# A change to a kernel

A Trainium2 kernel in raw Bass. Each change is traced through the code before it is run; then its result is given, and at the end why.

## The inputs

From the reference program:

~~~python
kernel_name = 'mk_vit_tower_cls_d2_tok_img1024_r4_85823e'
~~~

The reference program's inputs, by name, type and shape:

~~~text
x: float32 [8, 256, 64, 2]
cls_tok: float32 [1, 1, 256]
L0_tok_log_dt: float32 [256]
L0_tok_inv_A_real: float32 [256, 64]
L0_tok_A_imag: float32 [256, 64]
L0_tok_B_ri: float32 [256, 64, 2]
L0_attn_W_qkv: float32 [256, 768]
L0_attn_b_qkv: float32 [768]
L0_attn_W_proj: float32 [256, 256]
L0_attn_b_proj: float32 [256]
L0_ffn_Wr: float32 [256, 8]
L0_ffn_W1: float32 [8, 256, 384]
L0_ffn_W2: float32 [8, 384, 256]
L0_ffn_W3: float32 [8, 256, 384]
L1_attn_in_proj_w: float32 [768, 256]
L1_attn_in_proj_b: float32 [768]
L1_attn_out_proj_w: float32 [256, 256]
L1_attn_out_proj_b: float32 [256]
L1_attn_Qp_w: float32 [64, 256]
L1_attn_Qp_b: float32 [64]
L1_attn_Kp_w: float32 [64, 256]
L1_attn_Kp_b: float32 [64]
L1_attn_Vp_w: float32 [256, 256]
L1_attn_Vp_b: float32 [256]
L1_attn_lam: float32 []
L1_attn_ff1_w: float32 [1024, 256]
L1_attn_ff1_b: float32 [1024]
L1_attn_ff2_w: float32 [256, 1024]
L1_attn_ff2_b: float32 [256]
L1_attn_ln1_g: float32 [256]
L1_attn_ln1_b: float32 [256]
L1_attn_ln2_g: float32 [256]
L1_attn_ln2_b: float32 [256]
L1_ffn_w_gate: float32 [704, 256]
L1_ffn_w_up: float32 [704, 256]
L1_ffn_w_down: float32 [256, 704]
~~~

## The kernel

This version passes the check below. Parts that the changes do not touch are left out, as marked.

~~~python
import math
from contextlib import ExitStack
import concourse.bass as bass
from concourse import mybir
ALU = mybir.AluOpType
ACT = mybir.ActivationFunctionType
AX = mybir.AxisListType
F32 = mybir.dt.float32
I32 = mybir.dt.int32
U32 = mybir.dt.uint32
ds = bass.ds
P = 128
# ... lines 13 to 24 left out
        self.base, self.before, self.n = 0, 0, 0
    def begin(self):
        self.before, self.n = self.base + self.n, 0
# ... lines 28 to 445 left out
def banded_attention(nc, mem, w, d, loads, sem, sb, pb):
# ... lines 447 to 457 left out
    S = sb("ba_s", [P, 2, 2, TOK])
# ... lines 459 to 475 left out
    names = ("xn_ready", "x_ps", "xt_ready", "xc_ready", "q_ps", "k_ps", "qk_sb", "v_ps", "v_sb", "s_ps",
# ... lines 477 to 482 left out
    with nc.Block() as block:
# ... lines 484 to 595 left out
        def _(dve):
# ... lines 597 to 614 left out
            def values(u):
                dve.wait_ge(z["v_ps"], u + 1)
                tt(v[:, ds(u, 1), :, :] if not isinstance(u, int) else v[:, u],
                   ps[:, VB, :].rearrange("p (c d) -> p c d", c=2), bc(w["bv"][:, :], 1, 2), ALU.add
                   ).then_inc(z["v_sb"], 1)
# ... lines 620 to 643 left out
            def body(u, p, first, more):
# ... lines 645 to 654 left out
                if more:
                    values(u + 1)
# ... lines 657 to 668 left out
            values(0)
# ... lines 670 to 700 left out
        def _(pe):
# ... lines 702 to 725 left out
            def values(u, p):
                for t in range(2):
                    for k in range(KC):
                        last = nc.tensor.matmul(ps[:, VB, t * SEQ:(t + 1) * SEQ], xT[:, p, k, 1 + t * P:1 + (t + 1) * P],
                                                w["qkv"][:, k, 2 * SEQ:3 * SEQ],
                                                start=(k == 0), stop=(k == KC - 1))
                last.then_inc(z["v_ps"], 1)
# ... lines 733 to 800 left out
            def body(u, p, first, more):
# ... lines 802 to 814 left out
                values(u + 1, 1 - p)
# ... lines 816 to 823 left out
            values(0, 0)
# ... lines 825 to 882 left out
    before = sb("ex_before", [P, P])
# ... lines 884 to 1336 left out
def fused_attention(nc, mem, w, d, loads, sem, sb, pb):
# ... lines 1338 to 1412 left out
    names = ("norm_ready", "pst", "vst", "vtop", "vfin", "ast", "sig_ready", "w_ready", "wo_ready", "sbo_ps", "sbo_ready", "const_ready",
             "xnc_ready", "xct_ps", "xct_sb", "vc_ps", "vc_ready", "vc_out", "vc_in", "v2c_in", "xn_ready", "zb_ready", "x_ps", "x_taken",
             "q_ps", "q_taken", "k_ps", "k_taken", "qh_ready", "kh_ready", "ql_ready", "kl_ready", "blk_ready", "vblk_ready",
             "q_out", "k_out", "q_in", "k_in", "q2_ps", "q2_taken", "v_ps", "va_taken", "v2_taken", "v2_out", "cq_ps", "mc_ready",
# ... lines 1417 to 1444 left out
    with nc.Block() as block:
        @block.sync
        def _(sp):
# ... lines 1448 to 1491 left out
            def values_out(u, p):
                sp.wait_ge(z["v2_taken"], 2 * u + 2)
# ... lines 1494 to 1661 left out
                pool.wait_ge(z["nmh_ready"], 2 * u + k + 1)
                g.tensor_tensor(nms[:, :, k, 1], nm[:, :, group(k)], nms[:, :, k, 0], ALU.subtract
                                ).then_inc(z["nms_ready"], 1)
            def body(u, p, first, more, two, three):
                if more:
                    base(u + 1)
                    low_parts(u + 1, 1 - p)
                    class_blocks(u + 1, 1 - p)
                if not first:
                    shared_context(u - 1, 1 - p)
                share_weights(u, 0)
                if more:
                    class_values(u + 1, 1 - p)
                share_weights(u, 1)
                if two:
                    deviations(u + 2)
                if three:
                    routed_rows(u + 3)
                if more:
                    low_maxima(u + 1, 0)
                    low_maxima(u + 1, 1)
            low_parts(0, 0)
            class_blocks(0, 0)
            pool.wait_ge(z["sbo_ready"], 1)
            base(0)
            pool.wait_ge(z["xnc_ready"], 1)
            step(g.memset(zt[:, CLS, :], 0.0))
            step(g.tensor_tensor(zt[0:BATCH, CLS, :], xnc[0:BATCH, :], sbo[0:BATCH, :], ALU.add))
            step(g.memset(vblk[:, :, :, :], 0.0))
            step(g.tensor_copy(vblk[0:NH, 0, :, DH], ident[0:NH, 0:NH]))
            step(g.tensor_copy(vblk[0:NH, 1, :, DH], ident[0:NH, 0:NH]))
            deviations(1)
            routed_rows(2)
            low_maxima(0, 0)
            low_maxima(0, 1)
            class_values(0, 0)
            staged(pool, body)
            shared_context(BATCH - 1, 1)
        @block.scalar
        def _(act):
            cp = nc.scalar.activation
            cp(sg[:, 1:2], w["lam"][:, :], ACT.Exp, scale=-1.0).then_inc(z["ast"], 1)
            act.wait_ge(z["normc_ready"], 1)
            normalised(nc, mem, h, CLS, xnc[:, :]).then_inc(z["xnc_ready"], 1)
            def rows(u):
                if not isinstance(u, int) or u:
                    act.wait_ge(z["zb_ready"], u)
                    act.wait_ge(z["x_ps"], u)
                act.wait_ge(z["norm_ready"], u + 1)
                for t in range(2):
                    last = cp(xn[:, t, :], h[:, ds(2 * u + t, 1), :].rearrange("p o n -> p (o n)"), ACT.Identity, bias=dev[:, 1, t:t + 1],
                              scale=dev[:, 0, t:t + 1])
                last.then_inc(z["xn_ready"], 1)
            def turned_rows(u):
                act.wait_ge(z["x_ps"], u + 1)
                cp(xT[:, :, 0:1], xTc[:, :, ds(u, 1)], ACT.Copy)
                cp(xT[:, :, 1:TOK], ps[:, FB, :].rearrange("p (k t) -> p k t", k=KC), ACT.Copy).then_inc(z["x_taken"], 1)
            def queries(u, p):
                if not isinstance(u, int) or u >= 2:
                    act.wait_ge(z["ql_ready"], u - 1)
                    act.wait_ge(z["blk_ready"], 2 * u - 2)
                    act.wait_ge(z["ck_ps"], u - 1)
                for c in range(KC):
                    act.wait_ge(z["q_ps"], KC * u + c + 1)
                    cp(qf[:, p, c, :], ps[:, SB + c, 0:TOK], ACT.Identity, bias=w["bqk"][:, c:c + 1], scale=0.25
                       ).then_inc(z["q_taken"], 1)
            def keys(u):
                if not isinstance(u, int) or u:
                    act.wait_ge(z["kl_ready"], u)
                    act.wait_ge(z["blk_ready"], 2 * u)
                for c in range(KC):
                    act.wait_ge(z["k_ps"], KC * u + c + 1)
                    cp(kf[:, c, :], ps[:, SB + 2 + c, 0:TOK], ACT.Identity, bias=w["bqk"][:, KC + c:KC + c + 1]
                       ).then_inc(z["k_taken"], 1)
            def sparse_operands(u):
                act.wait_ge(z["q2_ps"], 2 * u + 1)
                cp(q2[0:R, :], ps[0:R, SB, 0:TOK], ACT.Identity, bias=w["bq2"][:, 0:1], scale=0.125
                   ).then_inc(z["q2_taken"], 1)
                act.wait_ge(z["q2_ps"], 2 * u + 2)
                cp(k2[0:R, :], ps[0:R, SB + 1, 0:TOK], ACT.Identity, bias=w["bq2"][:, 1:2]).then_inc(z["q2_taken"], 1)
            def values(u, p, t):
                if t == 0 and (not isinstance(u, int) or u >= 2):
                    act.wait_ge(z["quad_ps"], QUADS * (u - 1))
                act.wait_ge(z["v_ps"], 2 * u + t + 1)
                cp(v[:, p, t, :, 0:DH], ps[:, FB, 0:SEQ].rearrange("p (h d) -> p h d", h=NH), ACT.Copy
                   ).then_inc(z["va_taken"], 1)
            def class_probs(u, p):
                act.wait_ge(z["mc_ready"], u + 1)
                if not isinstance(u, int) or u:
                    act.wait_ge(z["pt_ps"], u)
                cp(pc[:, :], ps[0:NH, SB, 0:TOK], ACT.Exp, bias=nmc[:, 0:1]).then_inc(z["pc_ready"], 1)
                if not isinstance(u, int) or u:
                    act.wait_ge(z["s2row_out"], 16 * u)
                cp(s2row[:, :], ps[0:1, SB + 1, 0:TOK], ACT.Copy).then_inc(z["s2row_ready"], 1)
                act.wait_ge(z["pc_ready"], u + 1)
                if not isinstance(u, int) or u >= 2:
                    act.wait_ge(z["quad_ps"], QUADS * (u - 1))
                cp(e0T[0:NH, p, SEQ:TOK], pc[:, 0:1], ACT.Copy).then_inc(z["e0_ready"], 1)
            def turned_class_probs(u, p):
                act.wait_ge(z["pt_ps"], u + 1)
                cp(pcT[:, p, :, :], ps[:, FB, 0:2 * NH].rearrange("p (c h) -> p c h", c=2), ACT.Copy
                   ).then_inc(z["pt_taken"], 1)
            def turned_maxima(u, k):
                act.wait_ge(z["mt_ps"], 2 * u + k + 1)
                if not isinstance(u, int) or u:
                    act.wait_ge(z["m_in"], 16 * (2 * u + k - 1))
                cp(mT[:, k, :], ps[0:NH, FB, 0:SEQ], ACT.Copy).then_inc(z["mt_taken"], 1)
            def class_keys(u, p):
                act.wait_ge(z["ck_ps"], u + 1)
                cp(e0T[0:NH, p, 0:SEQ], ps[0:NH, FB, 0:SEQ], ACT.Exp).then_inc(z["e0_ready"], 1)
            def probs(u, j):
                act.wait_ge(z["st_ps"], N * u + j + 1)
                if not (isinstance(u, int) and u == 0 and j < 8):
                    act.wait_ge(z["quad_ps"], QUADS * u + j // 4 - 1)
                cp(eT[:, j % 8, :], ps[:, ST + j % 2, :], ACT.Exp).then_inc(z["e_ready"], 1)
            def take_quad(u, p, c):
                act.wait_ge(z["quad_ps"], QUADS * u + c + 1)
                if c == 0 and (not isinstance(u, int) or u >= 2):
                    act.wait_ge(z["proj_ps"], u - 1)
                    act.wait_ge(z["cc_ready"], u - 1)
                cp(cx[:, p, c, 0:TOK], ps[:, CB, 0:TOK], ACT.Copy).then_inc(z["cx_taken"], 1)
            def sparse_probs(u):
                if not isinstance(u, int) or u:
                    act.wait_ge(z["wk_done"], 2 * u)
                act.wait_ge(z["m2_ready"], u + 1)
                for t in range(2):
                    last = cp(E2[:, t, 0:TOK], ps[:, ST + t, 0:TOK], ACT.Exp, bias=nm2[:, t:t + 1],
                              accum_out=sums2[:, t:t + 1])
                last.then_inc(z["e2_ready"], 1)
            def class_row_probs():
                act.wait_ge(z["m2c_ready"], 1)
                cp(E2c[:, 0:TOK], s2c[:, :], ACT.Exp, bias=nm2c[:, 0:1], accum_out=sums2c[:, 0:1]
                   ).then_inc(z["e2c_ready"], 1)
            def turned_weights(u):
                act.wait_ge(z["wt_ps"], u + 1)
                if not isinstance(u, int) or u:
                    act.wait_ge(z["proj_ps"], u)
                cp(wT[:, :, :], ps[:, FB, :].rearrange("p (c q) -> p c q", c=2), ACT.Copy).then_inc(z["wt_taken"], 1)
            def turned_class_weights(u):
                act.wait_ge(z["wc_ps"], u + 1)
                cp(wTc[0:1, :], ps[0:1, FB, 0:2 * P], ACT.Copy).then_inc(z["wc_taken"], 1)
            def body(u, p, first, more, two, three):
                probs(u, 0)
                if more:
                    queries(u + 1, 1 - p)
                    keys(u + 1)
                probs(u, 1)
                turned_maxima(u, 1)
                probs(u, 2)
                probs(u, 3)
                class_keys(u, p)
                probs(u, 4)
                if more:
                    sparse_operands(u + 1)
                probs(u, 5)
                take_quad(u, p, 0)
                probs(u, 6)
                probs(u, 7)
                probs(u, 8)
                probs(u, 9)
                take_quad(u, p, 1)
                if more:
                    class_probs(u + 1, 1 - p)
                probs(u, 10)
                if more:
                    values(u + 1, 1 - p, 0)
                else:
# ... lines 1829 to 1832 left out
                if more:
                    values(u + 1, 1 - p, 1)
# ... lines 1835 to 1860 left out
            values(0, 0, 0)
            values(0, 0, 1)
# ... lines 1863 to 1871 left out
        def _(dve):
            tt, ts, stt = nc.vector.tensor_tensor, nc.vector.tensor_scalar, nc.vector.scalar_tensor_tensor
            s = Steps(dve, z["vst"])
            s(nc.vector.memset(rep[:, LAST:8], -1.0))
            s(nc.vector.memset(E2[:, :, TOK:W5], -1.0))
            s(nc.vector.memset(cx[:, :, :, TOK:TOKP], 1.0))
            s(nc.vector.memset(q2[R:P, :], 0.0))
            s(nc.vector.memset(k2[R:P, :], 0.0))
            s(nc.vector.memset(v2c[:, :, :], 0.0))
            s(nc.vector.memset(wTc[:, :], 0.0))
            s(nc.vector.memset(e0T[:, :, :], 0.0))
            s.wait()
            dve.sem_inc(z["const_ready"], 1)
            s(nc.vector.memset(ks[ROWS:P, :, :].bitcast(F32), 1.0))
            dve.wait_ge(z["ast"], 1)
            s(ts(sg[:, 0:1], sg[:, 1:2], 1.0, None, ALU.add))
            s.wait()
            s(nc.vector.reciprocal(sg[:, 0:1], sg[:, 0:1]))
            s.wait()
            s(ts(sg[:, 1:2], sg[:, 0:1], -1.0, 1.0, ALU.mult, ALU.add))
            s.wait()
            dve.sem_inc(z["sig_ready"], 1)
            def mix_class():
                rows = slice(0, BATCH)
                dve.wait_ge(z["got_c"], 32)
                for a in range(2):
                    s(stt(h[rows, CLS, :], xn[rows, a, :], share[rows, a, CLS:TILES], h[rows, CLS, :], ALU.mult, ALU.add))
                    s.wait()
                s(nc.vector.bn_stats(mem["bn"][:, CLS, :], h[:, CLS, :]))
                s.wait()
                nc.vector.bn_aggr(mem["mv"][:, CLS, :], mem["bn"][:, CLS, :]).then_inc(z["mixed"], 1)
            def mix(u, part):
                if part == 0:
                    mx.unit(u)
                    dve.wait_ge(z["got_in"], 64 * (u + 1))
                elif part == 2:
                    if not isinstance(u, int) or u:
                        dve.wait_ge(z["norm_ready"], u)
                    mx.wait()
                    dve.sem_inc(z["dve_go"], 1)
                    for t in range(2):
                        mx(nc.vector.bn_stats(bs[:, t, :], h[:, ds(2 * u + t, 1), :]))
                    return
                mx.wait()
                if part == 3:
                    dve.sem_inc(z["dve_go"], 1)
                    for t in range(2):
                        last = nc.vector.bn_aggr(av[:, t, :], bs[:, t, :])
                    last.then_inc(z["mixed"], 1)
                    mx.end()
                    return
                for t in range(2):
                    tile = ds(2 * u + t, 1)
                    mx(stt(h[:, tile, :], got[:, t, part, :].unsqueeze(1), share[:, part, tile], h[:, tile, :], ALU.mult,
                           ALU.add))
            def mix_all(u):
                for part in range(4):
                    mix(u, part)
            mx = Steps(dve, z["vcomb"], 6)
            mix_class()
            mix_all(0)
            s(nc.vector.memset(v[:, :, :, :, DH:STRIP], 0.0))
            s(nc.vector.memset(qs[ROWS:P, :, :].bitcast(F32), 0.0))
            s.wait()
            s(nc.vector.memset(v[:, :, :, :, DH:DH + 1], 1.0))
            s(nc.vector.memset(ks[0:ROWS, :, LONG:LONG + 1].bitcast(F32), 0.0))
            s.wait()
            dve.sem_inc(z["const_ready"], 1)
            TOP_STEPS = 2 * (2 * ROUNDS + 1) + 2 * 5
            st = Steps(dve, z["vtop"], TOP_STEPS)
            def high_queries(u, p):
                if not isinstance(u, int) or u:
                    dve.wait_ge(z["q_out"], 64 * u)
                dve.wait_ge(z["q_taken"], KC * (u + 1))
                high_part(nc.vector, qhl[:, 0], qf[:, p]).then_inc(z["qh_ready"], 1)
            def high_keys(u):
                if not isinstance(u, int) or u:
                    dve.wait_ge(z["k_out"], 64 * u)
                dve.wait_ge(z["k_taken"], KC * (u + 1))
                high_part(nc.vector, khl[:, 0], kf[:, :, :]).then_inc(z["kh_ready"], 1)
            def values(u, p, t):
# ... lines 1953 to 1959 stand in the diff
                    dve.wait_ge(z["pc_ready"], u)
                dve.wait_ge(z["cq_ps"], u + 1)
                nc.vector.tensor_reduce(nmc[:, :], ps[0:NH, SB, 0:TOK], AX.X, ALU.max, negate=True
                                        ).then_inc(z["mc_ready"], 1)
            def head_max(u, j):
                if j == 0 and (not isinstance(u, int) or u):
                    dve.wait_ge(z["ck_ps"], u)
                    dve.wait_ge(z["nms_ready"], 2 * u)
                dve.wait_ge(z["s_ps"], N * u + j + 1)
                b = bank(j)
                nc.vector.tensor_reduce(nm[:, :, j], ps[:, b:b + 2, 0:TOK], AX.X, ALU.max, negate=True
                                        ).then_inc(z["max_done"], 1)
            def high_maxima(u, k):
                if not isinstance(u, int) or u:
                    dve.wait_ge(z["mt_ps"], 2 * u + k - 1)
                dve.wait_ge(z["max_done"], N * u + 8 * k + 8)
                high_part(nc.vector, nms[:, :, k, 0], nm[:, :, group(k)]).then_inc(z["nmh_ready"], 1)
            def sparse_max(u):
                dve.wait_ge(z["s2_ps"], u + 1)
                if not isinstance(u, int) or u:
                    dve.wait_ge(z["e2_ready"], u)
                nc.vector.tensor_reduce(nm2[:, :], ps[:, ST:ST + 2, 0:TOK], AX.X, ALU.max, negate=True
                                        ).then_inc(z["m2_ready"], 1)
            def keep_round(s, r, src, dst, tp, rp):
                dve.sem_inc(z["dve_go"], 1)
                s(nc.vector.max(out=tp, in_=src if r == 0 else dst))
                s.wait()
                if r == ROUNDS - 1:
                    s(nc.vector.tensor_copy(rp[:, 0:LAST], tp[:, 0:LAST]))
                    s.wait()
                    tp = rp
                dve.sem_inc(z["dve_go"], 1)
                s(nc.vector.match_replace(out=dst, in_to_replace=tp, in_values=src if r == 0 else dst,
                                          imm_value=-2.0))
                s.wait()
            def kept_weights(s, src, dst, total, keptv, rv, om):
                s(stt(dst, dst, -1.5, src, ALU.is_lt, ALU.mult))
                s.wait()
                s(nc.vector.tensor_reduce(keptv, dst, AX.X, ALU.add))
                s.wait()
                s(stt(keptv, total, 1e-9, keptv, ALU.mult, ALU.add))
                s.wait()
                s(nc.vector.reciprocal(keptv, keptv))
                s.wait()
                s(ts(rv, keptv, om, None, ALU.mult))
                s.wait()
            def keep(u, t, r):
                if t == 0 and r == 0:
                    dve.wait_ge(z["e2_ready"], u + 1)
                    if not isinstance(u, int) or u:
                        dve.wait_ge(z["wc_ps"], u)
                keep_round(st, r, E2[:, t, :], WK[:, t, :], top[:, :], rep[:, :])
            def keep_weights(u, t):
                kept_weights(st, E2[:, t, 0:TOK], WK[:, t, 0:TOK], sums2[:, t:t + 1], kept[:, t:t + 1], r2[:, t:t + 1],
                             sg[:, 1:2])
                dve.sem_inc(z["wk_done"], 1)
            def shares(u):
                dve.wait_ge(z["sm_in"], 16 * (u + 1))
                if not isinstance(u, int) or u:
                    dve.wait_ge(z["rs_out"], 16 * u)
                nc.vector.reciprocal(rs[:, :], sm[:, :]).then_inc(z["rs_ready"], 1)
            def add_attention(u):
                dve.wait_ge(z["proj_ps"], u + 1)
                dve.wait_ge(z["zb_ready"], u + 1)
                tt(zt[:, ds(2 * u, 2), :], zt[:, ds(2 * u, 2), :], ps[:, FB, :].rearrange("p (t d) -> p t d", t=2),
                   ALU.add).then_inc(z["z_added"], 1)
            def statistics(u):
                dve.wait_ge(z["z_added"], u + 1)
                for t in range(2):
                    nc.vector.bn_stats(mem["bn"][:, ds(2 * u + t, 1), :], zt[:, ds(2 * u + t, 1), :]
                                       ).then_inc(z["vfin"], 1)
            def class_row_max():
                s(nc.vector.memset(E2c[:, TOK:W5], -1.0))
                dve.wait_ge(z["s2c_in"], 16)
                s(nc.vector.tensor_reduce(nm2c[:, :], s2c[:, :], AX.X, ALU.max, negate=True))
                s.wait()
                dve.sem_inc(z["m2c_ready"], 1)
            def class_row_weights():
                dve.wait_ge(z["e2c_ready"], 1)
                B8 = slice(0, BATCH)
                for r in range(ROUNDS):
                    keep_round(s, r, E2c[:, :], WKc[:, :], top[B8, :], rep[B8, :])
                kept_weights(s, E2c[:, 0:TOK], WKc[:, 0:TOK], sums2c[:, 0:1], kept[B8, 0:1], r2c[:, 0:1], sg[B8, 1:2])
                s(ts(WKc[:, 0:TOK], WKc[:, 0:TOK], r2c[:, 0:1], None, ALU.mult))
                s.wait()
                dve.sem_inc(z["wkc_ready"], 1)
                s(ts(d8[:, :], ident[B8, B8], WKc[:, 0:1], None, ALU.mult))
                dve.wait_ge(z["wct_ps"], 1)
                for c in range(2):
                    s(tt(wcm[:, c], bc(ps[:, SB, c * BATCH:(c + 1) * BATCH], 1, BATCH), mem["eye8"][:, :, :], ALU.mult))
                s.wait()
                dve.sem_inc(z["wcm_ready"], 1)
            def body(u, p, first, more, two, three):
                st.unit(u)
                rounds = iter([(t, r) for t in range(2) for r in range(ROUNDS)])
                for sl in range(SLOTS):
                    if sl == 1 and two:
                        mix(u + 2, 0)
                    if sl == 1 and more:
                        high_queries(u + 1, 1 - p)
                    if sl == 1 and two:
                        mix(u + 2, 1)
                    if sl == 1 and more:
                        high_keys(u + 1)
                    if sl in (5, 6) and two:
                        mix(u + 2, sl - 3)
                    if sl == 6 and not first:
                        add_attention(u - 1)
                    if sl == 7 and not first:
                        statistics(u - 1)
                    if sl == 8 and more:
                        class_max(u + 1)
                    elif sl == 8:
                        class_row_max()
                    if sl == 8 and more:
# ... lines 2075 to 2083 stand in the diff
                                sparse_max(u + 1)
                    for _ in range(ROUNDS_AT.get(sl, 0)):
                        t, r = next(rounds)
                        keep(u, t, r)
                        if r == ROUNDS - 1:
                            keep_weights(u, t)
                if not more:
                    class_row_weights()
                shares(u)
                st.end()
            high_queries(0, 0)
            high_keys(0)
            mix_all(1)
            dve.wait_ge(z["sbo_ps"], 1)
            s(stt(sbo[:, :], w["bo"][:, :], sg[:, 0:1], ps[:, ST + 1, 0:SEQ], ALU.mult, ALU.add))
            s.wait()
            dve.sem_inc(z["sbo_ready"], 1)
            dve.wait_ge(z["vc_ps"], 1)
            nc.vector.tensor_copy(vc8[:, 0:SEQ], ps[0:BATCH, ST, 0:SEQ]).then_inc(z["vc_ready"], 1)
            tt(vc8[:, SEQ:2 * SEQ], ps[0:BATCH, ST, SEQ:2 * SEQ], w["bv2"][0:BATCH, :], ALU.add
               ).then_inc(z["vc_ready"], 1)
            values(0, 0, 0)
            values(0, 0, 1)
            class_max(0)
            for j in range(N):
                head_max(0, j)
                if j % 8 == 7:
                    high_maxima(0, j // 8)
                if j == 9:
                    sparse_max(0)
            staged(dve, body)
            dve.wait_ge(z["vfin"], 2 * BATCH - 2)
            aggregate(nc, mem, range(2 * BATCH - 2))
            add_attention(BATCH - 1)
            statistics(BATCH - 1)
            dve.wait_ge(z["yc_ps"], 1)
            s(tt(zt[0:BATCH, CLS, :], zt[0:BATCH, CLS, :], ps[0:BATCH, SB + 2, 0:SEQ], ALU.add))
            s.wait()
            s(nc.vector.bn_stats(mem["bn"][:, CLS, :], zt[:, CLS, :]))
            s.wait()
            dve.wait_ge(z["vfin"], 2 * BATCH)
            aggregate(nc, mem, range(2 * BATCH - 2, TILES))
        @block.tensor
        def _(pe):
            mm = nc.tensor.matmul
            def turn_rows(u):
                pe.wait_ge(z["xn_ready"], u + 1)
                if not isinstance(u, int) or u:
                    pe.wait_ge(z["mt_taken"], 2 * u - 1)
                for k in range(KC):
                    for t in range(2):
                        last = nc.tensor.transpose(ps[:, FB, k * 2 * P + t * P:k * 2 * P + (t + 1) * P],
                                                   xn[:, t, k * P:(k + 1) * P], ident[:, :])
                last.then_inc(z["x_ps"], 1)
            def projected(u, j, name):
                pe.wait_ge(z["x_taken"], u + 1)
                if not isinstance(u, int) or u:
                    pe.wait_ge(z["max_done"], N * u + j - 1)
                for c in range(KC):
                    lo = (KC * j + c) * P
                    for k in range(KC):
                        last = mm(ps[:, SB + 2 * j + c, 0:TOK], w["qk"][:, k, lo:lo + P], xT[:, k, :],
                                  start=(k == 0), stop=(k == KC - 1))
                    last.then_inc(z[name], 1)
            def sparse_operands(u):
                pe.wait_ge(z["q_taken"], KC * (u + 1))
                for j in range(2):
                    for k in range(KC):
                        last = mm(ps[0:R, SB + j, 0:TOK], w["qk2"][:, k, j * R:(j + 1) * R], xT[:, k, :],
                                  start=(k == 0), stop=(k == KC - 1))
                    last.then_inc(z["q2_ps"], 1)
            def values(u, t):
                if t == 0 and isinstance(u, int) and u == 0:
                    pe.wait_ge(z["x_taken"], 1)
                elif t == 0 and isinstance(u, int) and u == 1:
                    pe.wait_ge(z["e0_ready"], 2)
                elif t == 0:
                    pe.wait_ge(z["z_added"], u - 1)
                else:
                    pe.wait_ge(z["va_taken"], 2 * u + 1)
                    pe.wait_ge(z["v2_taken"], 2 * u + 1)
                for k in range(KC):
                    last = mm(ps[:, FB, :], xT[:, k, 1 + t * P:1 + (t + 1) * P], w["v"][:, k, :], start=(k == 0),
                              stop=(k == KC - 1))
                last.then_inc(z["v_ps"], 1)
# ... lines 2169 to 2199 left out
            def turn_class_probs(u):
                pe.wait_ge(z["pc_ready"], u + 1)
                pe.wait_ge(z["va_taken"], 2 * u + 2)
                pe.wait_ge(z["v2_taken"], 2 * u + 2)
# ... lines 2204 to 2278 left out
            def project(u, p, done=False):
# ... lines 2280 to 2284 left out
                pe.wait_ge(z["v2_taken"], 2 * u + 2)
# ... lines 2286 to 2308 left out
            def body(u, p, first, more, two, three):
                for sl in range(SLOTS):
# ... lines 2311 to 2327 left out
                    if sl in (8, 10) and more:
                        values(u + 1, (sl - 8) // 2)
# ... lines 2330 to 2363 left out
            values(0, 0)
            values(0, 1)
# ... lines 2366 to 2669 left out
        bank = ps[:, 1 + j % 7, :]
# ... lines 2671 to 3080 left out
~~~

## The check

Each version is built for the chip and then run in the instruction-level simulator with its race detector on. The run must end, and the outputs must be finite and agree with the reference within bounds. A version can fail by a data race, a semaphore race, a deadlock, NaN or inf, wrong values, a read of memory that it has not written, or a refusal by the build. The simulator fills memory that was never written with NaN and refuses most reads of bytes that still belong to an earlier tile. The race detector takes semaphore waits and drains, with what follows from them, as order. Queue order serves between TensorE's matmuls and transposes, except in the row-tile case below; on another engine it does not order a compute instruction's write after an earlier compute instruction's read, whatever the distance. It also counts as data races, when nothing orders them, two engines on one PSUM bank and 32-partition quadrant, reads included; two matmuls from different row tiles of one tiling mode into one bank and quadrant; and two Pool instructions in which different Q7 cores both read or both write the same 16 partitions, the cores being counted from each operand's start partition. A wait on an engine's compute instruction covers its earlier compute instructions. Most reads of SBUF or PSUM bytes last written under another tensor's name are refused, padding included.

## Change 1, to the kernel above

~~~diff
--- before.py
+++ after.py
@@ -1953,7 +1953,7 @@
                 if t == 0 and (not isinstance(u, int) or u >= 2):
                     dve.wait_ge(z["proj_ps"], u - 1)
                     dve.wait_ge(z["v2_out"], 16 * (u - 1))
-                dve.wait_ge(z["va_taken"], 2 * u + t + 1)
+                dve.wait_ge(z["v_ps"], 2 * u + t + 1)
                 tt(v2[:, p, t, :], ps[:, FB, SEQ:2 * SEQ], w["bv2"][:, :], ALU.add).then_inc(z["v2_taken"], 1)
             def class_max(u):
                 if not isinstance(u, int) or u:
@@ -2075,9 +2075,9 @@
                         values(u + 1, 1 - p, 0)
                     if more:
                         for j in MAXES_AT.get(sl, ()):
+                            if j == 0:
+                                values(u + 1, 1 - p, 1)
                             head_max(u + 1, j)
-                            if j == 1:
-                                values(u + 1, 1 - p, 1)
                             if j % 8 == 7:
                                 high_maxima(u + 1, j // 8)
                             if j == 9:
~~~

### Trace

1. The diff, hunk by hunk.
   - Hunk one, vector `values(u, p, t)`: the wait on `z["va_taken"]` at `2 * u + t + 1` becomes a wait on `z["v_ps"]` at the same value. The guarded instruction reads `ps[:, FB, SEQ:2*SEQ]` and `w["bv2"]`, writes `v2[:, p, t, :]` and increments `v2_taken`.
   - Hunk two, vector `body`: `values(u + 1, 1 - p, 1)` moves from after `head_max(u + 1, 1)` to before `head_max(u + 1, 0)`. It touches the same `FB`, `v2` and `v2_taken`.

2. Hunk one, the producer. TensorE `values(u, t)` runs `mm(ps[:, FB, :], ...)` for each k in KC, then `last.then_inc(z["v_ps"], 1)`. The whole bank is written once per (u, t), so `v_ps` reaches 2u+t+1 when the product for (u, t) is complete. Is the vector operand written before it is read? Yes: the new wait covers the producing matmul directly, and the value 2u+t+1 names exactly this product. No stale or unwritten read follows.

3. The other reader. ScalarE `values(u, p, t)` has `act.wait_ge(z["v_ps"], 2 * u + t + 1)` and then `cp(v[:, p, t, :, 0:DH], ps[:, FB, 0:SEQ]...)` with `.then_inc(z["va_taken"], 1)`. It reads columns 0 to SEQ of the same `FB`, on all 128 partitions. The vector add reads columns SEQ to 2*SEQ of it, again on all partitions. `FB` is one index of the bank axis: `projected` takes separate bank indices `SB + 2 * j + c`, and one matmul fills `ps[:, FB, :]`, so it spans at most one bank. The columns are disjoint, while bank and quadrants are equal.

4. Does anything else order the two reads? Take the first trip, (0, 0). TensorE finishes and `v_ps` becomes 1. ScalarE waits for `v_ps` >= 1 and then copies. VectorE waits for `v_ps` >= 1 and then adds; for u = 0, t = 0 the guarded waits on `proj_ps` and `v2_out` are skipped. The prologue waits before it are `sbo_ps` and `vc_ps`, both named for TensorE products, plus VectorE's own steps. No printed wait there is on an increment that ScalarE makes after its copy. Could ScalarE instead run after the vector add? Its `values` contains no wait on `v2_taken`, so neither direction is closed.

5. The next trip, (0, 1). TensorE waits for `va_taken` >= 1 and `v2_taken` >= 1 before overwriting `FB`, so both reads of product 0 precede write 1. That closes read against write. After `v_ps` = 2, both engines are again released by the same increment, with no edge between them. A middle trip, u = 3, t = 0: ScalarE also waits for `quad_ps`, VectorE for `proj_ps` >= 2 and `v2_out` >= 32. These concern the buffers `v` and `v2` and earlier units, and none follows ScalarE's copy of v_ps 7. The last trip, u = BATCH-1, has the same shape.

6. Is a pair of reads harmful? The Trainium skill's PSUM page states that every pairing of two different engines on one bank and 32-partition quadrant raises `PSUM_COLLISION`, ScalarE read against VectorE read included, even at disjoint columns. The check likewise counts two engines on one bank and quadrant, reads included. The removed wait on `va_taken` was what kept the add after the copy, so this pair is now unordered.

7. Later users of `FB`. `turn_class_probs` waits for `va_taken` and `v2_taken` at 2u+2, so the bank is not reused before both reads end. Only the read pair is affected.

8. Hunk two. Could the earlier `values(u + 1, 1 - p, 1)` block VectorE for ever? It now needs `v_ps` = 2(u+1)+2, from TensorE slot 10, before `head_max(u + 1, 0)` can raise `max_done`. TensorE `values(u + 1, 1)` needs `va_taken` and `v2_taken` at 2(u+1)+1, and VectorE supplies the latter in slot 8's `values(u + 1, 1 - p, 0)`. Whether TensorE must pass a `max_done` wait for this unit before slot 10's product depends on lines left out, as do the numbers in `MAXES_AT`. A cycle is therefore possible but not shown. Any such cycle would lie inside the loop, after the prologue's (0, 0) pair.

9. Operands, shapes and engines of the moved add are unchanged, so nothing new arises for the build. The unordered read pair in `FB` is present on every schedule and is met already at `values(0, 0, 0)`, ahead of the merely possible cycle in the loop. The forecast is a data race by PSUM bank conflict between ScalarE and VectorE.

Verdict before the run: it fails with a data race (chance of passing: 3 in 100).

### Result

The version failed with a data race.

~~~text
PsumBankConflict: PSUM bank conflict (core 0): Activation READ(fa_ps) and the earlier DVE READ(fa_ps) both use PSUM bank 7, partitions 0-31, and nothing orders them: the earlier instruction is DVE instruction #636 and engine Activation is only synchronized with DVE instructions through #618.
Prior Instruction I-8861 : DVE TensorTensor wait:S[fa_v_ps]>=1 out=[dt.float32@fa_v2_set:[[1024, 128], [1, 256]]] in=[dt.float32@fa_ps_set+3840:[[4096, 128], [1, 256]], dt.float32@wf_bv2_set:[[256, 128], [1, 256]]] op=AluOpType.add  update:S[fa_v2_taken]++1
Current Instruction I-7957 : ACT Activation wait:S[fa_v_ps]>=1 out=[dt.float32@fa_v_set:[[2048, 128], [32, 16], [1, 16]]] in=[dt.float32@fa_ps_set+3584:[[4096, 128], [1, 256]], 0, 1, 0] func=ActivationFunctionType.Copy  update:S[fa_va_taken]++1
~~~

## Why change 1 failed

Another version passed the same check. Against the failing version:

~~~diff
--- before.py
+++ after.py
@@ -1742,7 +1742,7 @@
             def values(u, p, t):
                 if t == 0 and (not isinstance(u, int) or u >= 2):
                     act.wait_ge(z["quad_ps"], QUADS * (u - 1))
-                act.wait_ge(z["v_ps"], 2 * u + t + 1)
+                act.wait_ge(z["v2_taken"], 2 * u + t + 1)
                 cp(v[:, p, t, :, 0:DH], ps[:, FB, 0:SEQ].rearrange("p (h d) -> p h d", h=NH), ACT.Copy
                    ).then_inc(z["va_taken"], 1)
             def class_probs(u, p):
~~~

The first vector `values(0, 0, 0)` now waits on `dve.wait_ge(z["v_ps"], 2 * u + t + 1)`, which is `v_ps` >= 1. ScalarE's `values(0, 0, 0)` waits on the same `v_ps` >= 1, so one matmul increment releases both. VectorE reads `ps[:, FB, SEQ:2 * SEQ]` (offset 3840) and ScalarE `ps[:, FB, 0:SEQ]` (offset 3584). With 512 fp32 per bank, 3584 / 512 = 7, so both lie in bank 7.

In the message the add is DVE instruction #636, and Activation is synchronised with DVE only through #618, so nothing orders the copy after it. In the passing kernel the vector wait on `va_taken`, which ScalarE's copy increments, put the add second.

The rule comes from the check's statement (two engines on one bank and quadrant, reads included). The PSUM page agrees: ScalarE read against VectorE read raises `PSUM_COLLISION`, disjoint columns too. A chip would be harmed if the reads overlap; no chip run is shown.

The repair makes ScalarE wait on `v2_taken` at `2 * u + t + 1`, which the add increments. The copy then follows the add, and through it the matmul. This reverses the old order and cures the conflict.

The trace in hindsight. Steps 3 to 6 decided it: same bank, one releasing increment, no edge either way.

Step 4 is false in "The prologue waits before it are `sbo_ps` and `vc_ps`, both named for TensorE products": `high_queries(0, 0)` and `high_keys(0)` also wait on `q_taken` and `k_taken`, which ScalarE increments, and before the add there are also waits on `ast`, `got_c`, `got_in` and `norm_ready`. The verdict stands, since the message shows the pair unordered.

Step 8 left its cycle open on unprinted lines. The passing version keeps the moved `values(u + 1, 1 - p, 1)` and ran to its end, so the move alone causes no deadlock there.

To carry over. When a wait on one reader's increment is replaced by a wait on the producer's, check whether the old wait was also the sole order between two engines reading one PSUM bank and quadrant, where even disjoint columns collide.
